# Moving the later low-half subtractions from the Vector engine to GpSimd, with embedding gathers and MLP weight splitting interleaved by step

A Trainium2 kernel in raw Bass, reviewed for correctness before it was run.

## The reference

~~~python
import numpy as np
import jax
import jax.numpy as jnp
def _softmax(x, axis=-1):
    return jax.nn.softmax(x, axis=axis)
def _gelu(x):
    return jax.nn.gelu(x, approximate=True)
def _silu(x):
    return jax.nn.silu(x)
def _sigmoid(x):
    return jax.nn.sigmoid(x)
def _layernorm(x, axis=-1, eps=1e-05):
    m = jnp.mean(x, axis=axis, keepdims=True)
    v = jnp.var(x, axis=axis, keepdims=True)
    return (x - m) / jnp.sqrt(v + eps)
def _scatter_add(tgt, idx, src, axis=0):
    return tgt.at[idx].add(src)
def _segment_sum(src, seg, n):
    return jax.ops.segment_sum(src, seg, n)
kernel_name = 'mk_dlrm_tower_d1_rec_r8_8f5d8a'
def setup_inputs(seed: int=0):
    np.random.seed(seed)
    _w = jnp.asarray
    def _rec_inputs():
        import jax
        import jax.numpy as jnp
        _tk = jax.random.key(seed)
        dense_ctx = jax.random.normal(jax.random.fold_in(_tk, 190), (512, 16), jnp.float32)
        ids = jnp.stack([jax.random.randint(jax.random.fold_in(_tk, 200 + f), (512,), 0, v, jnp.int32) for f, v in enumerate([1000, 1250, 1250, 1250, 125000, 1000, 125000, 125000, 1000, 1250, 1000, 1000, 1000, 1250, 1250, 12500, 1250, 12500, 12500, 1000, 1000, 12500, 1250, 1000, 1250, 1000, 12500, 1000, 1250, 12500, 12500, 1250, 1250, 1000, 1000, 1000, 1250, 1250, 1000, 1250])], axis=1)
        tbl_0 = 0.05 * jax.random.normal(jax.random.fold_in(_tk, 500 + 0), (1000, 64), jnp.float32)
        tbl_1 = 0.05 * jax.random.normal(jax.random.fold_in(_tk, 500 + 1), (1250, 64), jnp.float32)
        tbl_2 = 0.05 * jax.random.normal(jax.random.fold_in(_tk, 500 + 2), (1250, 64), jnp.float32)
        tbl_3 = 0.05 * jax.random.normal(jax.random.fold_in(_tk, 500 + 3), (1250, 64), jnp.float32)
        tbl_4 = 0.05 * jax.random.normal(jax.random.fold_in(_tk, 500 + 4), (125000, 64), jnp.float32)
        tbl_5 = 0.05 * jax.random.normal(jax.random.fold_in(_tk, 500 + 5), (1000, 64), jnp.float32)
        tbl_6 = 0.05 * jax.random.normal(jax.random.fold_in(_tk, 500 + 6), (125000, 64), jnp.float32)
        tbl_7 = 0.05 * jax.random.normal(jax.random.fold_in(_tk, 500 + 7), (125000, 64), jnp.float32)
        tbl_8 = 0.05 * jax.random.normal(jax.random.fold_in(_tk, 500 + 8), (1000, 64), jnp.float32)
        tbl_9 = 0.05 * jax.random.normal(jax.random.fold_in(_tk, 500 + 9), (1250, 64), jnp.float32)
        tbl_10 = 0.05 * jax.random.normal(jax.random.fold_in(_tk, 500 + 10), (1000, 64), jnp.float32)
        tbl_11 = 0.05 * jax.random.normal(jax.random.fold_in(_tk, 500 + 11), (1000, 64), jnp.float32)
        tbl_12 = 0.05 * jax.random.normal(jax.random.fold_in(_tk, 500 + 12), (1000, 64), jnp.float32)
        tbl_13 = 0.05 * jax.random.normal(jax.random.fold_in(_tk, 500 + 13), (1250, 64), jnp.float32)
        tbl_14 = 0.05 * jax.random.normal(jax.random.fold_in(_tk, 500 + 14), (1250, 64), jnp.float32)
        tbl_15 = 0.05 * jax.random.normal(jax.random.fold_in(_tk, 500 + 15), (12500, 64), jnp.float32)
        tbl_16 = 0.05 * jax.random.normal(jax.random.fold_in(_tk, 500 + 16), (1250, 64), jnp.float32)
        tbl_17 = 0.05 * jax.random.normal(jax.random.fold_in(_tk, 500 + 17), (12500, 64), jnp.float32)
        tbl_18 = 0.05 * jax.random.normal(jax.random.fold_in(_tk, 500 + 18), (12500, 64), jnp.float32)
        tbl_19 = 0.05 * jax.random.normal(jax.random.fold_in(_tk, 500 + 19), (1000, 64), jnp.float32)
        tbl_20 = 0.05 * jax.random.normal(jax.random.fold_in(_tk, 500 + 20), (1000, 64), jnp.float32)
        tbl_21 = 0.05 * jax.random.normal(jax.random.fold_in(_tk, 500 + 21), (12500, 64), jnp.float32)
        tbl_22 = 0.05 * jax.random.normal(jax.random.fold_in(_tk, 500 + 22), (1250, 64), jnp.float32)
        tbl_23 = 0.05 * jax.random.normal(jax.random.fold_in(_tk, 500 + 23), (1000, 64), jnp.float32)
        tbl_24 = 0.05 * jax.random.normal(jax.random.fold_in(_tk, 500 + 24), (1250, 64), jnp.float32)
        tbl_25 = 0.05 * jax.random.normal(jax.random.fold_in(_tk, 500 + 25), (1000, 64), jnp.float32)
        tbl_26 = 0.05 * jax.random.normal(jax.random.fold_in(_tk, 500 + 26), (12500, 64), jnp.float32)
        tbl_27 = 0.05 * jax.random.normal(jax.random.fold_in(_tk, 500 + 27), (1000, 64), jnp.float32)
        tbl_28 = 0.05 * jax.random.normal(jax.random.fold_in(_tk, 500 + 28), (1250, 64), jnp.float32)
        tbl_29 = 0.05 * jax.random.normal(jax.random.fold_in(_tk, 500 + 29), (12500, 64), jnp.float32)
        tbl_30 = 0.05 * jax.random.normal(jax.random.fold_in(_tk, 500 + 30), (12500, 64), jnp.float32)
        tbl_31 = 0.05 * jax.random.normal(jax.random.fold_in(_tk, 500 + 31), (1250, 64), jnp.float32)
        tbl_32 = 0.05 * jax.random.normal(jax.random.fold_in(_tk, 500 + 32), (1250, 64), jnp.float32)
        tbl_33 = 0.05 * jax.random.normal(jax.random.fold_in(_tk, 500 + 33), (1000, 64), jnp.float32)
        tbl_34 = 0.05 * jax.random.normal(jax.random.fold_in(_tk, 500 + 34), (1000, 64), jnp.float32)
        tbl_35 = 0.05 * jax.random.normal(jax.random.fold_in(_tk, 500 + 35), (1000, 64), jnp.float32)
        tbl_36 = 0.05 * jax.random.normal(jax.random.fold_in(_tk, 500 + 36), (1250, 64), jnp.float32)
        tbl_37 = 0.05 * jax.random.normal(jax.random.fold_in(_tk, 500 + 37), (1250, 64), jnp.float32)
        tbl_38 = 0.05 * jax.random.normal(jax.random.fold_in(_tk, 500 + 38), (1000, 64), jnp.float32)
        tbl_39 = 0.05 * jax.random.normal(jax.random.fold_in(_tk, 500 + 39), (1250, 64), jnp.float32)
        _rk = jax.random.fold_in(_tk, 7)
        W_top1 = 0.0354441 * jax.random.normal(jax.random.fold_in(_tk, 801), (796, 512), jnp.float32)
        W_top2 = 0.0441942 * jax.random.normal(jax.random.fold_in(_tk, 802), (512, 256), jnp.float32)
        W_top3 = 0.0625 * jax.random.normal(jax.random.fold_in(_tk, 803), (256, 1), jnp.float32)
        b_top1 = jnp.zeros((512,), jnp.float32)
        b_top2 = jnp.zeros((256,), jnp.float32)
        return (dense_ctx, ids, tbl_0, tbl_1, tbl_2, tbl_3, tbl_4, tbl_5, tbl_6, tbl_7, tbl_8, tbl_9, tbl_10, tbl_11, tbl_12, tbl_13, tbl_14, tbl_15, tbl_16, tbl_17, tbl_18, tbl_19, tbl_20, tbl_21, tbl_22, tbl_23, tbl_24, tbl_25, tbl_26, tbl_27, tbl_28, tbl_29, tbl_30, tbl_31, tbl_32, tbl_33, tbl_34, tbl_35, tbl_36, tbl_37, tbl_38, tbl_39, W_top1, b_top1, W_top2, b_top2, W_top3)
    dense_ctx, ids, tbl_0, tbl_1, tbl_2, tbl_3, tbl_4, tbl_5, tbl_6, tbl_7, tbl_8, tbl_9, tbl_10, tbl_11, tbl_12, tbl_13, tbl_14, tbl_15, tbl_16, tbl_17, tbl_18, tbl_19, tbl_20, tbl_21, tbl_22, tbl_23, tbl_24, tbl_25, tbl_26, tbl_27, tbl_28, tbl_29, tbl_30, tbl_31, tbl_32, tbl_33, tbl_34, tbl_35, tbl_36, tbl_37, tbl_38, tbl_39, W_top1, b_top1, W_top2, b_top2, W_top3 = _rec_inputs()
    def _L0_rec_setup():
        import jax, jax.numpy as jnp
        import numpy as np
        B, N, E = (1024, 40, 64)
        P = N * (N - 1) // 2
        def _pair_indices(n):
            row, col = ([], [])
            for i in range(n - 1):
                for j in range(i + 1, n):
                    row.append(i)
                    col.append(j)
            return (np.asarray(row), np.asarray(col))
        key = jax.random.key(seed)
        k1, k2 = jax.random.split(key)
        inputs = jax.random.normal(k1, (B, N, E), dtype=jnp.float32)
        std = float(np.sqrt(2.0 / (E + E)))
        param = jax.random.normal(k2, (E, P, E), dtype=jnp.float32) * std
        return {'inputs': inputs, 'param': param}
    _L0_rec_all = _L0_rec_setup()
    _L0_rec_in = {k: v for k, v in _L0_rec_all.items() if k in ('param',)}
    del _L0_rec_all
    return {'dense_ctx': dense_ctx, 'ids': ids, 'tbl_0': tbl_0, 'tbl_1': tbl_1, 'tbl_2': tbl_2, 'tbl_3': tbl_3, 'tbl_4': tbl_4, 'tbl_5': tbl_5, 'tbl_6': tbl_6, 'tbl_7': tbl_7, 'tbl_8': tbl_8, 'tbl_9': tbl_9, 'tbl_10': tbl_10, 'tbl_11': tbl_11, 'tbl_12': tbl_12, 'tbl_13': tbl_13, 'tbl_14': tbl_14, 'tbl_15': tbl_15, 'tbl_16': tbl_16, 'tbl_17': tbl_17, 'tbl_18': tbl_18, 'tbl_19': tbl_19, 'tbl_20': tbl_20, 'tbl_21': tbl_21, 'tbl_22': tbl_22, 'tbl_23': tbl_23, 'tbl_24': tbl_24, 'tbl_25': tbl_25, 'tbl_26': tbl_26, 'tbl_27': tbl_27, 'tbl_28': tbl_28, 'tbl_29': tbl_29, 'tbl_30': tbl_30, 'tbl_31': tbl_31, 'tbl_32': tbl_32, 'tbl_33': tbl_33, 'tbl_34': tbl_34, 'tbl_35': tbl_35, 'tbl_36': tbl_36, 'tbl_37': tbl_37, 'tbl_38': tbl_38, 'tbl_39': tbl_39, 'W_top1': W_top1, 'b_top1': b_top1, 'W_top2': W_top2, 'b_top2': b_top2, 'W_top3': W_top3, 'L0_rec_param': _L0_rec_in['param']}
def reference(dense_ctx, ids, tbl_0, tbl_1, tbl_2, tbl_3, tbl_4, tbl_5, tbl_6, tbl_7, tbl_8, tbl_9, tbl_10, tbl_11, tbl_12, tbl_13, tbl_14, tbl_15, tbl_16, tbl_17, tbl_18, tbl_19, tbl_20, tbl_21, tbl_22, tbl_23, tbl_24, tbl_25, tbl_26, tbl_27, tbl_28, tbl_29, tbl_30, tbl_31, tbl_32, tbl_33, tbl_34, tbl_35, tbl_36, tbl_37, tbl_38, tbl_39, W_top1, b_top1, W_top2, b_top2, W_top3, L0_rec_param):
    import jax
    import jax.numpy as jnp
    def _L0_rec_ref(inputs, param):
        import jax, jax.numpy as jnp
        import numpy as np
        B, N, E = (1024, 40, 64)
        P = N * (N - 1) // 2
        def _pair_indices(n):
            row, col = ([], [])
            for i in range(n - 1):
                for j in range(i + 1, n):
                    row.append(i)
                    col.append(j)
            return (np.asarray(row), np.asarray(col))
        n = inputs.shape[1]
        rowidx, colidx = _pair_indices(n)
        p = inputs[:, rowidx]
        q = inputs[:, colidx]
        out = jnp.einsum('bie,fie,bif->bi', p, param, q)
        return out[:, None, :]
    e = jnp.stack([tbl_0[ids[:, 0]], tbl_1[ids[:, 1]], tbl_2[ids[:, 2]], tbl_3[ids[:, 3]], tbl_4[ids[:, 4]], tbl_5[ids[:, 5]], tbl_6[ids[:, 6]], tbl_7[ids[:, 7]], tbl_8[ids[:, 8]], tbl_9[ids[:, 9]], tbl_10[ids[:, 10]], tbl_11[ids[:, 11]], tbl_12[ids[:, 12]], tbl_13[ids[:, 13]], tbl_14[ids[:, 14]], tbl_15[ids[:, 15]], tbl_16[ids[:, 16]], tbl_17[ids[:, 17]], tbl_18[ids[:, 18]], tbl_19[ids[:, 19]], tbl_20[ids[:, 20]], tbl_21[ids[:, 21]], tbl_22[ids[:, 22]], tbl_23[ids[:, 23]], tbl_24[ids[:, 24]], tbl_25[ids[:, 25]], tbl_26[ids[:, 26]], tbl_27[ids[:, 27]], tbl_28[ids[:, 28]], tbl_29[ids[:, 29]], tbl_30[ids[:, 30]], tbl_31[ids[:, 31]], tbl_32[ids[:, 32]], tbl_33[ids[:, 33]], tbl_34[ids[:, 34]], tbl_35[ids[:, 35]], tbl_36[ids[:, 36]], tbl_37[ids[:, 37]], tbl_38[ids[:, 38]], tbl_39[ids[:, 39]]], axis=1)
    z = _L0_rec_ref(e, L0_rec_param)
    z = z.reshape(z.shape[0], -1)
    h = jnp.concatenate([z, dense_ctx], axis=1)
    h = jnp.maximum(h @ W_top1 + b_top1, 0.0)
    h = jnp.maximum(h @ W_top2 + b_top2, 0.0)
    y = h @ W_top3
    return y
_drawn_inputs = setup_inputs
def setup_inputs(seed=0):
    import zlib
    import numpy as np
    out = dict(_drawn_inputs(seed))
    spreads = {'b_top1': (0.0, 0.1), 'b_top2': (0.0, 0.1)}
    factors = {}
    for name, (base, spread) in spreads.items():
        noise = np.random.default_rng([zlib.crc32(name.encode()), seed]).standard_normal(out[name].shape)
        drawn = base * np.exp(spread * noise) if base else spread * noise
        out[name] = jnp.asarray(drawn.astype(out[name].dtype))
    for name, factor in factors.items():
        out[name] = (out[name] * factor).astype(out[name].dtype)
    return out
~~~

## The kernel before

This version passed the check below.

~~~python
from contextlib import ExitStack
import concourse.bass as bass
from concourse import mybir
P = 128
BATCH = 512
TABLES = 40
EMB = 64
DENSE = 16
HID1 = 512
HID2 = 256
BLOCKS = TABLES // 2
ROWBLKS = BATCH // P
QUAD = 32
F32 = mybir.dt.float32
F32R = mybir.dt.float32r
I32 = mybir.dt.int32
ALU = mybir.AluOpType
ACT = mybir.ActivationFunctionType
def plan_steps():
    steps, ends = [], []
    for m in range(BLOCKS):
        steps += [("cross", m, j) for j in range(m)]
        if m % 2:
            steps.append(("diag", m - 1, m))
        ends.append(len(steps))
    return steps, ends
def tile_pairs():
    tiles = []
    for kind, m, j in plan_steps()[0]:
        if kind == "cross":
            tiles += [((2 * j, c), (2 * j + 1, c)) for c in (2 * m, 2 * m + 1)]
        else:
            tiles += [((2 * k, 2 * k + 1), None) for k in (m, j)]
    return tiles
STEPS, BLOCK_END = plan_steps()
NSTEPS = len(STEPS)
CHUNK = 5
CHUNKS = NSTEPS // CHUNK
BATCH_STEPS = 2
ZTILES = 2 * P // QUAD * QUAD // 4
ZSTEPS = ZTILES // 2
ZCHUNKS = -(-NSTEPS // ZSTEPS)
DENSE_ROW = 8
def z_row(tile, odd):
    chunk, at = divmod(tile, ZTILES)
    return chunk * P + (at % 4) * QUAD + 2 * (at // 4) + odd
RAW_SLOTS = 2
W_SLOTS = 3
X_SLOTS = 3
V_SLOTS = 3
PROD_SLOTS = 6
BLOCK_LEAD = 8
ROW_SLOTS = 4
def block_prep_at():
    at = {0: [0, 1]}
    for m in range(1, BLOCKS - 1):
        at.setdefault(max(BLOCK_END[m - 1], BLOCK_END[m] - BLOCK_LEAD), []).append(m + 1)
    return at
def chunk_prep_at():
    at = {0: [0, 1]}
    for k in range(2, CHUNKS):
        at.setdefault(CHUNK * (k - 2) + 1, []).append(k)
    return at
def dlrm_tower(nc, dense_t, ids, tables, weights, w1, b1, w2, b2, w3, ident_in, out):
    assert NSTEPS % CHUNK == 0 and NSTEPS % BATCH_STEPS == 0
    prep_block, prep_chunk = block_prep_at(), chunk_prep_at()
    K1 = ZCHUNKS
    K2 = HID1 // P
    K3 = HID2 // P
    SPLIT_MLP_AT = 2 * NSTEPS // 3
    SPLIT_MLP_EVERY = 5
    with ExitStack() as ctx:
        def sb(name, shape, dt):
            return ctx.enter_context(nc.sbuf_tensor(name, shape, dt))
        def sem(name):
            return ctx.enter_context(nc.semaphore(name))
        ident = sb("ident", [P, P + 2 * QUAD], F32)
        selector = sb("selector", [P, 2 * QUAD], F32)
        ids_sb = sb("ids_sb", [P, ROWBLKS, TABLES], I32)
        rows = sb("rows", [P, ROW_SLOTS, ROWBLKS, 2, EMB], F32)
        x_t = sb("x_t", [P, BLOCKS, BATCH], F32)
        x_split = sb("x_split", [P, 2, 2, BATCH], F32R)
        x_dup = sb("x_dup", [P, X_SLOTS, 2, 2, BATCH], F32R)
        raw = sb("raw", [P, RAW_SLOTS, CHUNK * P], F32)
        w_high = sb("w_high", [P, 2, CHUNK * P], F32R)
        w_low = sb("w_low", [P, 2, CHUNK * P], F32R)
        w_st = sb("w_st", [P, W_SLOTS, 2, CHUNK * P], F32R)
        prod = sb("prod", [P, PROD_SLOTS, 2, BATCH], F32)
        z_high = sb("z_high", [P, K1, BATCH], F32R)
        z_low = sb("z_low", [P, K1, BATCH], F32R)
        w3_sb = sb("w3_sb", [P, K3], F32)
        b1_sb = sb("b1_sb", [P, K2], F32)
        b2_sb = sb("b2_sb", [P, K3], F32)
        dense_sb = sb("dense_sb", [DENSE, BATCH], F32)
        w1_raw = sb("w1_raw", [P, HID1], F32)
        w1_high = sb("w1_high", [P, K1, HID1], F32R)
        w1_low = sb("w1_low", [P, K1, HID1], F32R)
        w2_raw = sb("w2_raw", [P, HID2], F32)
        w2_high = sb("w2_high", [P, K2, HID2], F32R)
        w2_low = sb("w2_low", [P, K2, HID2], F32R)
        h1 = prod[:, 0:2, :, :].rearrange("p a b n -> p (a b) n")
        h1_high = x_dup[:, 0, :, :, :].rearrange("p a b n -> p (a b) n")
        h1_low = x_dup[:, 1, :, :, :].rearrange("p a b n -> p (a b) n")
        h2 = prod[:, 4, :, :]
        y_sb = prod[0:1, 5, 0, :]
        v_ps = ctx.enter_context(nc.psum_tensor("v_ps", [P, V_SLOTS, 2, BATCH], F32))
        z_ps = ctx.enter_context(nc.psum_tensor("z_ps", [P, BATCH], F32))
        t_ps = ctx.enter_context(nc.psum_tensor("t_ps", [P, BATCH], F32))
        h1_ps = v_ps[:, 0:2, :, :].rearrange("p a b n -> p (a b) n")
        h2_ps = v_ps[:, 2, :, :]
        y_ps = t_ps[0:1, :]
        consts_loaded = sem("consts_loaded")
        ids_loaded = sem("ids_loaded")
        mlp_loaded = sem("mlp_loaded")
        w1_loaded = sem("w1_loaded")
        w2_loaded = sem("w2_loaded")
        gathered = [sem(f"gathered{m}") for m in range(BLOCKS)]
        transposed = sem("transposed")
        x_copied = sem("x_copied")
        x_low_done = sem("x_low_done")
        x_dup_moved = [sem(f"x_dup_moved{i}") for i in range(X_SLOTS)]
        raw_loaded = [sem(f"raw_loaded{i}") for i in range(RAW_SLOTS)]
        w_high_done = sem("w_high_done")
        w_st_high = sem("w_st_high")
        w_low_done = sem("w_low_done")
        w_low_moved = [sem(f"w_low_moved{i}") for i in range(W_SLOTS)]
        v_done = sem("v_done")
        prod_done = sem("prod_done")
        reduced = sem("reduced")
        z_high_done = sem("z_high_done")
        z_low_done = sem("z_low_done")
        w1_high_done = sem("w1_high_done")
        w1_low_done = sem("w1_low_done")
        w2_high_done = sem("w2_high_done")
        w2_low_done = sem("w2_low_done")
        h1_summed = sem("h1_summed")
        h1_done = sem("h1_done")
        h1_high_done = sem("h1_high_done")
        h1_low_done = sem("h1_low_done")
        h2_summed = sem("h2_summed")
        h2_done = sem("h2_done")
        y_summed = sem("y_summed")
        y_done = sem("y_done")
        y_stored = sem("y_stored")
        block = ctx.enter_context(nc.Block())
        def selector_at(tile):
            first = QUAD - 1 - 2 * (tile % ZTILES // 4)
            return selector[:, first:first + QUAD]
        def blocks_before(t):
            return sum(len(v) for at, v in prep_block.items() if at <= t)
        @block.sync
        def _(sp):
            sp.dma_start(ids_sb[:, :, :], ids.rearrange("(k p) c -> p k c", p=P)).then_inc(ids_loaded, 16)
            sp.dma_start(ident[:, :], ident_in[:, 0:P + 2 * QUAD]).then_inc(consts_loaded, 16)
            sp.dma_start(selector[:, :], ident_in[:, P + 2 * QUAD:]).then_inc(consts_loaded, 16)
            sp.dma_start(dense_sb[:, :], dense_t).then_inc(consts_loaded, 16)
            def load_raw(k):
                if k >= RAW_SLOTS:
                    sp.wait_ge(w_high_done, k - RAW_SLOTS + 1)
                    sp.wait_ge(w_st_high, 2 * (k - RAW_SLOTS + 1))
                    sp.wait_ge(w_low_done, k - RAW_SLOTS + 1)
                sp.dma_start(raw[:, k % RAW_SLOTS, :], weights[:, k * CHUNK * P:(k + 1) * CHUNK * P]) \
                    .then_inc(raw_loaded[k % RAW_SLOTS], 16)
            def move_low(k):
                sp.wait_ge(w_low_done, k + 1)
                if k >= W_SLOTS:
                    sp.wait_ge(v_done, CHUNK * (k - W_SLOTS + 1))
                sp.dma_start(w_st[EMB:P, k % W_SLOTS, 0, :].bitcast(F32), w_low[0:EMB, k % 2, :].bitcast(F32)) \
                    .then_inc(w_low_moved[k % W_SLOTS], 16)
                sp.dma_start(w_st[0:EMB, k % W_SLOTS, 1, :].bitcast(F32), w_low[EMB:P, k % 2, :].bitcast(F32)) \
                    .then_inc(w_low_moved[k % W_SLOTS], 16)
            def duplicate(m):
                sp.wait_ge(x_copied, 2 * (m + 1))
                sp.wait_ge(x_low_done, m + 1)
                if m >= X_SLOTS:
                    sp.wait_ge(v_done, BLOCK_END[(m - X_SLOTS) | 1])
                for half in range(2):
                    for table in range(2):
                        sp.dma_start(x_dup[half * EMB:(half + 1) * EMB, m % X_SLOTS, table, :, :].bitcast(F32),
                                     x_split[table * EMB:(table + 1) * EMB, m % 2, :, :].bitcast(F32)) \
                            .then_inc(x_dup_moved[m % X_SLOTS], 16)
            for k in range(RAW_SLOTS):
                load_raw(k)
            for t in range(NSTEPS):
                for k in prep_chunk.get(t, []):
                    move_low(k)
                    if k + 1 >= RAW_SLOTS and k + 1 < CHUNKS:
                        load_raw(k + 1)
                for m in prep_block.get(t, []):
                    duplicate(m)
                if t == CHUNK:
                    sp.dma_start(b1_sb[:, :], b1).then_inc(mlp_loaded, 16)
                    sp.dma_start(b2_sb[:, :], b2).then_inc(mlp_loaded, 16)
                    sp.dma_start(w3_sb[:, :], w3).then_inc(mlp_loaded, 16)
            sp.wait_ge(y_done, 1)
            sp.dma_start(out, y_sb).then_inc(y_stored, 16)
            sp.wait_ge(y_stored, 16)
        @block.gpsimd
        def _(pool):
            def split_mlp_weights():
                for k in range(K1):
                    if k >= 1:
                        pool.wait_ge(w1_low_done, k)
                    nc.gpsimd.dma_start(w1_raw[:, :], w1[k * P:(k + 1) * P, :]).then_inc(w1_loaded, 16)
                    pool.wait_ge(w1_high_done, k + 1)
                    nc.gpsimd.tensor_tensor(w1_low[:, k, :], w1_raw[:, :], w1_high[:, k, :],
                                            ALU.subtract).then_inc(w1_low_done, 1)
                for k in range(K2):
                    if k >= 1:
                        pool.wait_ge(w2_low_done, k)
                    nc.gpsimd.dma_start(w2_raw[:, :], w2[k * P:(k + 1) * P, :]).then_inc(w2_loaded, 16)
                    pool.wait_ge(w2_high_done, k + 1)
                    nc.gpsimd.tensor_tensor(w2_low[:, k, :], w2_raw[:, :], w2_high[:, k, :],
                                            ALU.subtract).then_inc(w2_low_done, 1)
            pool.wait_ge(ids_loaded, 16)
            for c in range(TABLES):
                m = c // 2
                if c % 2 == 0 and m >= ROW_SLOTS:
                    pool.wait_ge(transposed, m - ROW_SLOTS + 1)
                for k in range(ROWBLKS):
                    pool.indirect_dma_start(
                        rows[:, m % ROW_SLOTS, k, c % 2, :], None, tables[c],
                        bass.IndirectOffsetOnAxis(ap=ids_sb[:, k, c:c + 1], axis=0),
                    ).then_inc(gathered[m], 16)
            split_mlp_weights()
        @block.scalar
        def _(act):
            def split_chunk(k):
                act.wait_ge(raw_loaded[k % RAW_SLOTS], 16 * (k // RAW_SLOTS + 1))
                if k >= 2:
                    act.wait_ge(w_low_done, k - 1)
                nc.scalar.activation(w_high[:, k % 2, :], raw[:, k % RAW_SLOTS, :], ACT.Copy) \
                    .then_inc(w_high_done, 1)
                if k >= W_SLOTS:
                    act.wait_ge(v_done, CHUNK * (k - W_SLOTS + 1))
                for tile in range(2):
                    half = slice(tile * EMB, (tile + 1) * EMB)
                    nc.scalar.activation(w_st[half, k % W_SLOTS, tile, :], raw[half, k % RAW_SLOTS, :],
                                         ACT.Copy).then_inc(w_st_high, 1)
            def copy_block(m):
                act.wait_ge(transposed, m + 1)
                nc.scalar.activation(x_t[:, m, :], t_ps[:, :], ACT.Copy).then_inc(x_copied, 1)
                if m >= 2:
                    act.wait_ge(x_dup_moved[(m - 2) % X_SLOTS], 64 * ((m - 2) // X_SLOTS + 1))
                    act.wait_ge(x_low_done, m - 1)
                nc.scalar.activation(x_split[:, m % 2, 0, :], t_ps[:, :], ACT.Copy).then_inc(x_copied, 1)
            def z_chunk(n):
                act.wait_ge(reduced, min((n + 1) * ZSTEPS, NSTEPS) // BATCH_STEPS)
                nc.scalar.activation(z_high[:, n, :], z_ps[:, :], ACT.Copy).then_inc(z_high_done, 1)
            for t in range(NSTEPS):
                for k in prep_chunk.get(t, []):
                    split_chunk(k)
                for m in prep_block.get(t, []):
                    copy_block(m)
                if t >= ZSTEPS + 4 and (t - 4) % ZSTEPS == 0:
                    z_chunk((t - 4) // ZSTEPS - 1)
                k, rest = divmod(t - SPLIT_MLP_AT, SPLIT_MLP_EVERY)
                if rest == 0 and 0 <= k < K1:
                    act.wait_ge(w1_loaded, 16 * (k + 1))
                    nc.scalar.activation(w1_high[:, k, :], w1_raw[:, :], ACT.Copy).then_inc(w1_high_done, 1)
                k -= K1
                if rest == 0 and 0 <= k < K2:
                    act.wait_ge(w2_loaded, 16 * (k + 1))
                    nc.scalar.activation(w2_high[:, k, :], w2_raw[:, :], ACT.Copy).then_inc(w2_high_done, 1)
            z_chunk(ZCHUNKS - 1)
            act.wait_ge(mlp_loaded, 48)
            for i in range(K2):
                act.wait_ge(h1_summed, i + 1)
                nc.scalar.activation(h1[:, i, :], h1_ps[:, i, :], ACT.Relu, bias=b1_sb[:, i:i + 1]) \
                    .then_inc(h1_done, 1)
                nc.scalar.activation(h1_high[:, i, :], h1_ps[:, i, :], ACT.Relu, bias=b1_sb[:, i:i + 1]) \
                    .then_inc(h1_high_done, 1)
            for i in range(K3):
                act.wait_ge(h2_summed, i + 1)
                nc.scalar.activation(h2[:, i, :], h2_ps[:, i, :], ACT.Relu, bias=b2_sb[:, i:i + 1]) \
                    .then_inc(h2_done, 1)
            act.wait_ge(y_summed, 1)
            nc.scalar.activation(y_sb, y_ps, ACT.Copy).then_inc(y_done, 1)
        @block.vector
        def _(dve):
            def low_chunk(k):
                dve.wait_ge(w_high_done, k + 1)
                if k >= 2:
                    dve.wait_ge(w_low_moved[(k - 2) % W_SLOTS], 32 * ((k - 2) // W_SLOTS + 1))
                nc.vector.tensor_tensor(w_low[:, k % 2, :], raw[:, k % RAW_SLOTS, :], w_high[:, k % 2, :],
                                        ALU.subtract).then_inc(w_low_done, 1)
            def low_block(m):
                dve.wait_ge(x_copied, 2 * (m + 1))
                if m >= 2:
                    dve.wait_ge(x_dup_moved[(m - 2) % X_SLOTS], 64 * ((m - 2) // X_SLOTS + 1))
                nc.vector.tensor_tensor(x_split[:, m % 2, 1, :], x_t[:, m, :], x_split[:, m % 2, 0, :],
                                        ALU.subtract).then_inc(x_low_done, 1)
            def z_chunk(n):
                dve.wait_ge(z_high_done, n + 1)
                nc.vector.tensor_tensor(z_low[:, n, :], z_ps[:, :], z_high[:, n, :], ALU.subtract) \
                    .then_inc(z_low_done, 1)
            def multiply(t):
                kind, m, j = STEPS[t]
                dve.wait_ge(v_done, t + 1)
                if t >= PROD_SLOTS:
                    dve.wait_ge(reduced, (t - PROD_SLOTS) // BATCH_STEPS + 1)
                if kind == "cross":
                    x = x_t[:, j, :].unsqueeze(1).to_broadcast([P, 2, BATCH])
                else:
                    x = x_t[:, m:m + 2, :]
                nc.vector.tensor_tensor(prod[:, t % PROD_SLOTS, :, :], v_ps[:, t % V_SLOTS, :, :], x,
                                        ALU.mult).then_inc(prod_done, 1)
            for t in range(NSTEPS):
                for k in prep_chunk.get(t, []):
                    low_chunk(k)
                for m in prep_block.get(t, []):
                    low_block(m)
                if t >= ZSTEPS + 4 and (t - 4) % ZSTEPS == 0:
                    z_chunk((t - 4) // ZSTEPS - 1)
                multiply(t)
            z_chunk(ZCHUNKS - 1)
            for i in range(K2):
                dve.wait_ge(h1_done, i + 1)
                dve.wait_ge(h1_high_done, i + 1)
                nc.vector.tensor_tensor(h1_low[:, i, :], h1[:, i, :], h1_high[:, i, :], ALU.subtract) \
                    .then_inc(h1_low_done, 1)
        @block.tensor
        def _(pe):
            def transpose_block(m):
                pe.wait_ge(gathered[m], 16 * 2 * ROWBLKS)
                if m >= 1:
                    pe.wait_ge(x_copied, 2 * m)
                for k in range(ROWBLKS):
                    last = nc.tensor.transpose(
                        t_ps[:, k * P:(k + 1) * P],
                        rows[:, m % ROW_SLOTS, k, :, :].rearrange("p c e -> p (c e)"),
                        ident[:, QUAD:QUAD + P])
                last.then_inc(transposed, 1)
            def bilinear(t):
                kind, m, j = STEPS[t]
                k, at = divmod(t, CHUNK)
                if at == 0:
                    pe.wait_ge(w_st_high, 2 * (k + 1))
                    pe.wait_ge(w_low_moved[k % W_SLOTS], 32 * (k // W_SLOTS + 1))
                newest = max(m, j)
                pe.wait_ge(x_dup_moved[newest % X_SLOTS], 64 * (newest // X_SLOTS + 1))
                if t >= V_SLOTS:
                    pe.wait_ge(prod_done, t - V_SLOTS + 1)
                for tile in range(2):
                    blk, table = (m, tile) if kind == "cross" else ((m, j)[tile], 1)
                    for part in range(2):
                        last = nc.tensor.matmul(
                            v_ps[:, t % V_SLOTS, tile, :],
                            w_st[:, k % W_SLOTS, tile, at * P:(at + 1) * P],
                            x_dup[:, blk % X_SLOTS, table, part, :],
                            start=(part == 0), stop=(part == 1))
                last.then_inc(v_done, 1)
            def reduce_batch(n):
                t0 = n * BATCH_STEPS
                chunk = t0 // ZSTEPS
                pe.wait_ge(prod_done, t0 + BATCH_STEPS)
                if t0 % ZSTEPS == 0 and chunk >= 1:
                    pe.wait_ge(z_high_done, chunk)
                    pe.wait_ge(z_low_done, chunk)
                last_of_chunk = t0 % ZSTEPS == ZSTEPS - BATCH_STEPS or t0 == NSTEPS - BATCH_STEPS
                for i in range(2 * BATCH_STEPS):
                    step, tile = t0 + i // 2, 2 * t0 + i
                    quad = tile % 4
                    ends = last_of_chunk and not (quad == 0 and t0 == NSTEPS - BATCH_STEPS)
                    last = nc.tensor.matmul(z_ps[quad * QUAD:(quad + 1) * QUAD, :], selector_at(tile),
                                            prod[:, step % PROD_SLOTS, i % 2, :],
                                            start=(t0 % ZSTEPS == 0), stop=ends)
                if t0 == NSTEPS - BATCH_STEPS:
                    last = nc.tensor.matmul(z_ps[0:QUAD, :],
                                            ident[0:DENSE, QUAD - DENSE_ROW:2 * QUAD - DENSE_ROW],
                                            dense_sb[:, :], start=False, stop=True)
                last.then_inc(reduced, 1)
            pe.wait_ge(consts_loaded, 48)
            for t in range(NSTEPS):
                for m in prep_block.get(t, []):
                    transpose_block(m)
                bilinear(t)
                if t >= V_SLOTS and (t - V_SLOTS) % BATCH_STEPS == BATCH_STEPS - 1:
                    reduce_batch((t - V_SLOTS) // BATCH_STEPS)
            for n in range((NSTEPS - 1 - V_SLOTS - BATCH_STEPS + 1) // BATCH_STEPS + 1, NSTEPS // BATCH_STEPS):
                reduce_batch(n)
            def layer(out_ps, w_hi, w_lo, in_hi, in_lo, chunks, in_ready, summed):
                for n in range(chunks):
                    if in_ready is not None:
                        in_ready(n)
                    for p, (w, x) in enumerate(((w_hi, in_hi), (w_lo, in_hi), (w_hi, in_lo))):
                        last = nc.tensor.matmul(out_ps, w(n), x(n), start=(n == 0 and p == 0),
                                                stop=(n == chunks - 1 and p == 2))
                last.then_inc(summed, 1)
            pe.wait_ge(prod_done, NSTEPS)
            pe.wait_ge(w1_high_done, K1)
            pe.wait_ge(w1_low_done, K1)
            def z_ready(n):
                pe.wait_ge(z_high_done, n + 1)
                pe.wait_ge(z_low_done, n + 1)
            def h1_ready(n):
                pe.wait_ge(h1_high_done, n + 1)
                pe.wait_ge(h1_low_done, n + 1)
            for i in range(K2):
                cols = slice(i * P, (i + 1) * P)
                layer(h1_ps[:, i, :], lambda n: w1_high[:, n, cols], lambda n: w1_low[:, n, cols],
                      lambda n: z_high[:, n, :], lambda n: z_low[:, n, :], K1, z_ready if i == 0 else None,
                      h1_summed)
            pe.wait_ge(w2_high_done, K2)
            pe.wait_ge(w2_low_done, K2)
            for i in range(K3):
                cols = slice(i * P, (i + 1) * P)
                layer(h2_ps[:, i, :], lambda n: w2_high[:, n, cols], lambda n: w2_low[:, n, cols],
                      lambda n: h1_high[:, n, :], lambda n: h1_low[:, n, :], K2, h1_ready if i == 0 else None,
                      h2_summed)
            pe.wait_ge(mlp_loaded, 48)
            pe.wait_ge(x_copied, 2 * BLOCKS)
            for n in range(K3):
                pe.wait_ge(h2_done, n + 1)
                last = nc.tensor.matmul(y_ps, w3_sb[:, n:n + 1], h2[:, n, :], start=(n == 0),
                                        stop=(n == K3 - 1))
            last.then_inc(y_summed, 1)
def kernel(**inputs):
    import numpy as np
    import concourse.bacc as bacc
    from concourse.bass_utils import run_bass_kernel_spmd
    pair_of = {}
    for r in range(TABLES - 1):
        for c in range(r + 1, TABLES):
            pair_of[(r, c)] = len(pair_of)
    tiles = tile_pairs()
    param = np.asarray(inputs["L0_rec_param"])
    npairs = param.shape[1]
    order = np.array([[npairs if rc is None else pair_of[rc] for rc in t] for t in tiles])
    padded = np.concatenate([param, np.zeros((EMB, 1, EMB), param.dtype)], axis=1)
    weights = padded[:, order.reshape(NSTEPS, 2, 2), :]
    weights = np.ascontiguousarray(weights.transpose(2, 0, 1, 3, 4).reshape(P, NSTEPS * P))
    w_top1 = np.asarray(inputs["W_top1"])
    w1 = np.zeros((ZCHUNKS * P, HID1), w_top1.dtype)
    for t, pairs in enumerate(tiles):
        for odd, rc in enumerate(pairs):
            if rc is not None:
                w1[z_row(t, odd)] = w_top1[pair_of[rc]]
    dense_at = (ZCHUNKS - 1) * P + DENSE_ROW
    w1[dense_at:dense_at + DENSE] = w_top1[npairs:]
    consts = np.zeros((P, P + 4 * QUAD), np.float32)
    consts[:, QUAD:QUAD + P] = np.eye(P, dtype=np.float32)
    consts[0:EMB, P + 2 * QUAD + QUAD - 1] = 1.0
    consts[EMB:P, P + 2 * QUAD + QUAD] = 1.0
    arrays = {
        "dense_t": np.ascontiguousarray(np.asarray(inputs["dense_ctx"]).T),
        "ids": np.ascontiguousarray(inputs["ids"]),
        "weights": weights,
        "w1": w1,
        "b1": np.ascontiguousarray(np.asarray(inputs["b_top1"]).reshape(-1, P).T),
        "w2": np.ascontiguousarray(inputs["W_top2"]),
        "b2": np.ascontiguousarray(np.asarray(inputs["b_top2"]).reshape(-1, P).T),
        "w3": np.ascontiguousarray(np.asarray(inputs["W_top3"]).reshape(-1, P).T),
        "consts": consts,
    }
    for c in range(TABLES):
        arrays[f"tbl_{c}"] = np.ascontiguousarray(inputs[f"tbl_{c}"])
    nc = bacc.Bacc("TRN2", target_bir_lowering=False, num_devices=1)
    dram = {name: nc.dram_tensor(name, a.shape, mybir.dt.from_np(a.dtype), kind="ExternalInput").ap()
            for name, a in arrays.items()}
    y = nc.dram_tensor("y", (1, BATCH), F32, kind="ExternalOutput").ap()
    dlrm_tower(nc, dram["dense_t"], dram["ids"], [dram[f"tbl_{c}"] for c in range(TABLES)], dram["weights"],
               dram["w1"], dram["b1"], dram["w2"], dram["b2"], dram["w3"], dram["consts"], y)
    result = run_bass_kernel_spmd(nc, [arrays], core_ids=[0])
    return result.results[0]["y"].reshape(BATCH, 1)
~~~

## The change

The Vector engine has a multiply at every one of the 200 steps and also computed the float32r remainders of weight chunks and embedding blocks. From step 60 on, those remainder subtractions move to GpSimd, which by then has issued most of its gathers. The last gathers are spread at two a step, once their row slots are due to be free, and the MLP weight splits take fixed steps shared with the Scalar engine. The subtraction helpers become engine-neutral, so both engines use the same waits and semaphores.

~~~diff
--- before.py
+++ after.py
@@ -49,8 +49,10 @@
 X_SLOTS = 3
 V_SLOTS = 3
 PROD_SLOTS = 6
 BLOCK_LEAD = 8
+POOL_FROM = 60
+GATHERS_A_STEP = 2
 ROW_SLOTS = 4
 def block_prep_at():
     at = {0: [0, 1]}
     for m in range(1, BLOCKS - 1):
@@ -60,16 +62,29 @@
     at = {0: [0, 1]}
     for k in range(2, CHUNKS):
         at.setdefault(CHUNK * (k - 2) + 1, []).append(k)
     return at
+def gather_after():
+    ready = {m: t for t, v in block_prep_at().items() for m in v}
+    free_at = [0 if m < ROW_SLOTS else ready[m - ROW_SLOTS] for m in range(BLOCKS)]
+    queue = [(m, table, k) for m in range(BLOCKS) for table in range(2) for k in range(ROWBLKS)]
+    first = [q for q in queue if free_at[q[0]] < POOL_FROM]
+    queue = queue[len(first):]
+    at = {POOL_FROM - 1: first}
+    for t in range(POOL_FROM, NSTEPS):
+        now = [q for q in queue[:GATHERS_A_STEP] if free_at[q[0]] < t]
+        queue = queue[len(now):]
+        at[t] = now
+    assert not queue
+    return at
 def dlrm_tower(nc, dense_t, ids, tables, weights, w1, b1, w2, b2, w3, ident_in, out):
     assert NSTEPS % CHUNK == 0 and NSTEPS % BATCH_STEPS == 0
     prep_block, prep_chunk = block_prep_at(), chunk_prep_at()
     K1 = ZCHUNKS
     K2 = HID1 // P
     K3 = HID2 // P
-    SPLIT_MLP_AT = 2 * NSTEPS // 3
-    SPLIT_MLP_EVERY = 5
+    mlp_parts = [(1, k) for k in range(K1)] + [(2, k) for k in range(K2)]
+    split_mlp_at = {2 * NSTEPS // 3 + 5 * i: part for i, part in enumerate(mlp_parts)}
     with ExitStack() as ctx:
         def sb(name, shape, dt):
             return ctx.enter_context(nc.sbuf_tensor(name, shape, dt))
         def sem(name):
@@ -145,10 +160,20 @@
         block = ctx.enter_context(nc.Block())
         def selector_at(tile):
             first = QUAD - 1 - 2 * (tile % ZTILES // 4)
             return selector[:, first:first + QUAD]
-        def blocks_before(t):
-            return sum(len(v) for at, v in prep_block.items() if at <= t)
+        def low_chunk(eng, k):
+            eng.wait_ge(w_high_done, k + 1)
+            if k >= 2:
+                eng.wait_ge(w_low_moved[(k - 2) % W_SLOTS], 32 * ((k - 2) // W_SLOTS + 1))
+            eng.tensor_tensor(w_low[:, k % 2, :], raw[:, k % RAW_SLOTS, :], w_high[:, k % 2, :],
+                              ALU.subtract).then_inc(w_low_done, 1)
+        def low_block(eng, m):
+            eng.wait_ge(x_copied, 2 * (m + 1))
+            if m >= 2:
+                eng.wait_ge(x_dup_moved[(m - 2) % X_SLOTS], 64 * ((m - 2) // X_SLOTS + 1))
+            eng.tensor_tensor(x_split[:, m % 2, 1, :], x_t[:, m, :], x_split[:, m % 2, 0, :],
+                              ALU.subtract).then_inc(x_low_done, 1)
         @block.sync
         def _(sp):
             sp.dma_start(ids_sb[:, :, :], ids.rearrange("(k p) c -> p k c", p=P)).then_inc(ids_loaded, 16)
             sp.dma_start(ident[:, :], ident_in[:, 0:P + 2 * QUAD]).then_inc(consts_loaded, 16)
@@ -196,34 +221,36 @@
             sp.dma_start(out, y_sb).then_inc(y_stored, 16)
             sp.wait_ge(y_stored, 16)
         @block.gpsimd
         def _(pool):
-            def split_mlp_weights():
-                for k in range(K1):
-                    if k >= 1:
-                        pool.wait_ge(w1_low_done, k)
-                    nc.gpsimd.dma_start(w1_raw[:, :], w1[k * P:(k + 1) * P, :]).then_inc(w1_loaded, 16)
-                    pool.wait_ge(w1_high_done, k + 1)
-                    nc.gpsimd.tensor_tensor(w1_low[:, k, :], w1_raw[:, :], w1_high[:, k, :],
-                                            ALU.subtract).then_inc(w1_low_done, 1)
-                for k in range(K2):
-                    if k >= 1:
-                        pool.wait_ge(w2_low_done, k)
-                    nc.gpsimd.dma_start(w2_raw[:, :], w2[k * P:(k + 1) * P, :]).then_inc(w2_loaded, 16)
-                    pool.wait_ge(w2_high_done, k + 1)
-                    nc.gpsimd.tensor_tensor(w2_low[:, k, :], w2_raw[:, :], w2_high[:, k, :],
-                                            ALU.subtract).then_inc(w2_low_done, 1)
+            def split_mlp_weights(part):
+                layer, k = part
+                src, sb_raw, loaded, high, low, high_done, low_done = (
+                    (w1, w1_raw, w1_loaded, w1_high, w1_low, w1_high_done, w1_low_done) if layer == 1 else
+                    (w2, w2_raw, w2_loaded, w2_high, w2_low, w2_high_done, w2_low_done))
+                if k >= 1:
+                    pool.wait_ge(low_done, k)
+                pool.dma_start(sb_raw[:, :], src[k * P:(k + 1) * P, :]).then_inc(loaded, 16)
+                pool.wait_ge(high_done, k + 1)
+                pool.tensor_tensor(low[:, k, :], sb_raw[:, :], high[:, k, :], ALU.subtract) \
+                    .then_inc(low_done, 1)
             pool.wait_ge(ids_loaded, 16)
-            for c in range(TABLES):
-                m = c // 2
-                if c % 2 == 0 and m >= ROW_SLOTS:
-                    pool.wait_ge(transposed, m - ROW_SLOTS + 1)
-                for k in range(ROWBLKS):
+            for t, gathers in gather_after().items():
+                if t >= POOL_FROM:
+                    for k in prep_chunk.get(t, []):
+                        low_chunk(pool, k)
+                    for m in prep_block.get(t, []):
+                        low_block(pool, m)
+                for m, table, k in gathers:
+                    if m >= ROW_SLOTS and table == 0 and k == 0:
+                        pool.wait_ge(transposed, m - ROW_SLOTS + 1)
+                    c = 2 * m + table
                     pool.indirect_dma_start(
-                        rows[:, m % ROW_SLOTS, k, c % 2, :], None, tables[c],
+                        rows[:, m % ROW_SLOTS, k, table, :], None, tables[c],
                         bass.IndirectOffsetOnAxis(ap=ids_sb[:, k, c:c + 1], axis=0),
                     ).then_inc(gathered[m], 16)
-            split_mlp_weights()
+                if t in split_mlp_at:
+                    split_mlp_weights(split_mlp_at[t])
         @block.scalar
         def _(act):
             def split_chunk(k):
                 act.wait_ge(raw_loaded[k % RAW_SLOTS], 16 * (k // RAW_SLOTS + 1))
@@ -253,14 +280,13 @@
                 for m in prep_block.get(t, []):
                     copy_block(m)
                 if t >= ZSTEPS + 4 and (t - 4) % ZSTEPS == 0:
                     z_chunk((t - 4) // ZSTEPS - 1)
-                k, rest = divmod(t - SPLIT_MLP_AT, SPLIT_MLP_EVERY)
-                if rest == 0 and 0 <= k < K1:
+                layer, k = split_mlp_at.get(t, (0, 0))
+                if layer == 1:
                     act.wait_ge(w1_loaded, 16 * (k + 1))
                     nc.scalar.activation(w1_high[:, k, :], w1_raw[:, :], ACT.Copy).then_inc(w1_high_done, 1)
-                k -= K1
-                if rest == 0 and 0 <= k < K2:
+                if layer == 2:
                     act.wait_ge(w2_loaded, 16 * (k + 1))
                     nc.scalar.activation(w2_high[:, k, :], w2_raw[:, :], ACT.Copy).then_inc(w2_high_done, 1)
             z_chunk(ZCHUNKS - 1)
             act.wait_ge(mlp_loaded, 48)
@@ -277,20 +303,8 @@
             act.wait_ge(y_summed, 1)
             nc.scalar.activation(y_sb, y_ps, ACT.Copy).then_inc(y_done, 1)
         @block.vector
         def _(dve):
-            def low_chunk(k):
-                dve.wait_ge(w_high_done, k + 1)
-                if k >= 2:
-                    dve.wait_ge(w_low_moved[(k - 2) % W_SLOTS], 32 * ((k - 2) // W_SLOTS + 1))
-                nc.vector.tensor_tensor(w_low[:, k % 2, :], raw[:, k % RAW_SLOTS, :], w_high[:, k % 2, :],
-                                        ALU.subtract).then_inc(w_low_done, 1)
-            def low_block(m):
-                dve.wait_ge(x_copied, 2 * (m + 1))
-                if m >= 2:
-                    dve.wait_ge(x_dup_moved[(m - 2) % X_SLOTS], 64 * ((m - 2) // X_SLOTS + 1))
-                nc.vector.tensor_tensor(x_split[:, m % 2, 1, :], x_t[:, m, :], x_split[:, m % 2, 0, :],
-                                        ALU.subtract).then_inc(x_low_done, 1)
             def z_chunk(n):
                 dve.wait_ge(z_high_done, n + 1)
                 nc.vector.tensor_tensor(z_low[:, n, :], z_ps[:, :], z_high[:, n, :], ALU.subtract) \
                     .then_inc(z_low_done, 1)
@@ -305,12 +319,13 @@
                     x = x_t[:, m:m + 2, :]
                 nc.vector.tensor_tensor(prod[:, t % PROD_SLOTS, :, :], v_ps[:, t % V_SLOTS, :, :], x,
                                         ALU.mult).then_inc(prod_done, 1)
             for t in range(NSTEPS):
-                for k in prep_chunk.get(t, []):
-                    low_chunk(k)
-                for m in prep_block.get(t, []):
-                    low_block(m)
+                if t < POOL_FROM:
+                    for k in prep_chunk.get(t, []):
+                        low_chunk(dve, k)
+                    for m in prep_block.get(t, []):
+                        low_block(dve, m)
                 if t >= ZSTEPS + 4 and (t - 4) % ZSTEPS == 0:
                     z_chunk((t - 4) // ZSTEPS - 1)
                 multiply(t)
             z_chunk(ZCHUNKS - 1)
~~~

## The check

The check is the build for the chip, then a run in the instruction-level simulator with its race detector on. The run must end, and the outputs must be finite and agree with the reference within bounds. The ways it can end:

A. it passes
B. a data race: two accesses to the same memory (SBUF, PSUM or DRAM) that nothing orders, a PSUM bank conflict among them
C. a semaphore race: a wait that different increments can meet, or an increment or clear that is not ordered with a wait and can change what the wait sees
D. deadlock or hang: instructions wait on each other for ever, whether the build finds the cycle, the simulator stops, or the run times out
E. NaN or inf turns up in an output or on the way
F. wrong values: finite, but they differ from the reference by more than the check allows
G. a read of memory that was never written or still holds another tile's data, or an access out of bounds
H. the build refuses the kernel: no space, an operand or instruction that the hardware rules do not allow, or a check of the builder such as low-precision accumulation
I. the chip stops the program with an error

## The review, before the run

**Schedule.** `NSTEPS` is 200 and `CHUNKS` is 40. Blocks 11, 12 and 13 are prepared at steps 52, 64 and 76; chunks 13 and 14 at steps 56 and 61. So DVE keeps chunks 0–13 and blocks 0–11, and Pool takes chunks 14–39 and blocks 12–19. Each is done exactly once.

**Least trusted place: one counter, two incrementing engines.** If Pool's first increment could overtake DVE's last one, a threshold would be met by the wrong producer.

- `w_low_done`: Pool's chunk 14 waits `w_high_done >= 15`. ACT's own wait there is only `w_low_done >= 13`, which does not cover chunk 13. However, ACT also waits for raw chunk 14. SP issues `load_raw(14)` directly after `move_low(13)`, which waits `w_low_done >= 14`. DVE's 14th increment therefore precedes Pool's 15th.
- `x_low_done`: Pool's block 12 waits `x_copied >= 26`. ACT's `copy_block(12)` waits only `x_low_done >= 11`, so block 11 is again not covered directly. It also waits `transposed >= 13`. PE transposes block 12 at step 64, after `bilinear(60)`, whose newest block is 11. That step waits `x_dup_moved[2] >= 256`, and SP issued that copy after `x_low_done >= 12`. This one is ordered too.

**Ordering that DVE lost.** Its `x_copied` wait used to cover `multiply`'s reads of `x_t`. From step 60, `multiply(t)` waits `v_done >= t + 1`. PE reached that only after `x_dup_moved` for the newest block, and SP issued those copies after `x_copied >= 2 * (m + 1)`. That covers every j below m and both blocks of a diagonal step.

**Buffer reuse across the handover.**
- `w_low`: chunk 14 overwrites slot 0 after `w_low_moved[0] >= 160`, the end of chunk 12's copies.
- `raw` and `w_high`: reloads wait on `w_low_done`, which counts Pool's reads.
- `x_split` part 1: block 12 waits `x_dup_moved[1] >= 256`, block 10's copies. Part 0 is protected by ACT's waits on `x_dup_moved` and `x_low_done`.
- Pool never reads what Pool computed, so the lack of a barrier between Q7 cores (the Trainium skill, "GPSIMD Engine Reference") does not bite. `w1_raw` and `w2_raw` are reloaded after `pool.wait_ge(low_done, k)`.

**Gathers.** The first list holds blocks 0–15, 128 gathers; its last wait is `transposed >= 12`, met by PE at step 52. Blocks 16–19 go at steps 65–68, 77–80, 91–94 and 105–108. They wait for transposes at steps 64, 76, 90 and 104. PE needs those rows at 120, 136, 154 and 172. All 160 are issued, so `assert not queue` holds. The wait only at `table == 0 and k == 0` suffices because the queue is block-major.

**Deadlock.** Pool at step t waits for ACT or PE at step t or earlier and for older SP copies. SP at t waits for Pool at t. From chunk 2 on, PE reads chunks prepared at least nine steps earlier, for example chunk 14 at step 70 against 61. The MLP parts fall at 133, 138, …, 183 on both Pool and ACT: Pool issues the load, ACT waits for it and writes the high part, then Pool subtracts. ACT at 133 needs Pool through 133, which needs ACT only through 131 apart from that handshake. No cycle appears.

**MLP counts.** Seven W1 and four W2 parts match PE's waits on `K1` and `K2`. Their order is the same on both engines.

**Build and numerics.** Pool already did float32 minus float32r subtractions into float32r for the MLP weights. The moved operands are all in SBUF, with the same dtypes and layouts as before. Allocations and semaphore totals are unchanged. PSUM use, start flags and weight order are untouched.

The remaining doubt is a builder or detector rule stricter than the happens-before order traced here.

A 91%, B 2%, C 3%, D 2%, E 0%, F 1%, G 0%, H 1%, I 0%

Forecast: A

## The result

The version passed the check.

## Which parts matter

Each of these was run through the same check:

- the change without its part at lines 200 to 225 (from `def split_mlp_weights():`) of the kernel before: deadlocked ("DeadlockException: Deadlock detected! / simulate(): machine quiescent with 6 timeline(s) still parked — deadlock: /   core 0 I-1202: parked on SemWait { wait: SyncWait { sync_type: semaphore, id: 132, ant_name: Some("raw_loaded1"), wait_mode: sem_ge_imm, wait_value: Some(128), wait_reg: None }, receive_overhead_ns: 4 }")
- the change without its part at lines 281 to 312 (from `def low_chunk(k):`) of the kernel before: failed with a data race ("RaceCondition: Single-core race (core 0) / WRITE(w_low) without proper synchronization with prior op WRITE(w_low) which is Pool instruction #134, but this WRITE is only synchronized with Pool instructions through #4. / Prior Instruction I-911 :  PL TensorTensor wait:S[w_low_moved0]>=160 out=[dt.float32r@w_low_set:[[1280, 128], [1, 640]]] in=[dt.float32@raw_set:[[1280, 128], [1, 640]], dt.float32r@w_high_set:[[1280, 128], [1, 640]]] op=AluOpType.subtract  update:S[w_low_done]++1")

## Why

The change rests on three things: each remainder is computed by exactly one engine, each shared counter is raised in order across the handover, and Pool's single queue never places a far-off wait in front of work that others need sooner.

**One engine per remainder.** DVE's chunk and block subtractions now run under `if t < POOL_FROM:` and Pool's under `if t >= POOL_FROM:`, both over the same `prep_chunk` and `prep_block`. Two runs with a part left out decide this.

- With the old Pool part, nobody subtracts chunk 14 or later. In code order, SP at step 61 runs `move_low(14)`, which waits `w_low_done` for 15, and only afterwards issues `load_raw(15)`. ACT at step 66 waits `raw_loaded[1]` for 16 × 8 = 128, the printed wait. ACT waits for SP, and SP waits for an increment that no engine makes.
- With the old DVE part, both engines subtract chunk 14. The printed Pool instruction waits `w_low_moved0` for 160, which is chunk 14's wait (32 × (12 // 3 + 1)). The detector found another write of `w_low` not ordered with it.

No preparation falls on step 60 itself (the nearest are 56 and 61, and 52 and 64), so an off-by-one at that boundary would do no harm.

**The counters at the handover.** `w_low_done` and `x_low_done` are each raised by DVE first and Pool afterwards.

- For chunks, Pool's subtraction of chunk 14 needs ACT's copy, which needs `load_raw(14)`. SP issues that load after `move_low(13)`, whose line `sp.wait_ge(w_low_done, k + 1)` waits for DVE's 14th increment.
- For blocks, Pool's block 12 needs ACT's copies, which need PE's transpose at step 64. PE ran `bilinear(60)` before that, and it waits for the copies of block 11. SP issued those after `sp.wait_ge(x_low_done, m + 1)`.

The second chain depends on where the handover lies. With `POOL_FROM = 20`, DVE would keep block 7 (step 18) and Pool would start with block 8 (step 24). PE transposes block 8 ahead of `bilinear(24)`, the first step that waits for block 7's copies, so this chain would be missing. Another path would still give the order: `bilinear(23)` waits `prod_done` for 21, and DVE issues block 7's subtraction before `multiply(18)`. That was not run.

**Ordering that DVE gave up.** DVE no longer waits for `x_copied` after step 60, yet `multiply` reads `x_t`. Its wait `dve.wait_ge(v_done, t + 1)` still reaches ACT's copy: PE waited on `x_dup_moved` for the newest block, and SP started those DMAs after `sp.wait_ge(x_copied, 2 * (m + 1))`.

**Pool's order.** From chunk 2 on, chunk k is prepared at step 5(k − 2) + 1 and first used by PE at 5k, nine steps later. Blocks 16 to 19 are gathered from steps 65, 77, 91 and 105, each one step after the transpose that frees their row slots.

The older order, every gather first, would put block 17's wait for `transposed` at 14 (PE step 76) ahead of chunk 14's subtraction. PE needs that chunk at step 70, so Pool and PE would wait for each other. That was not run.

The MLP parts need the same care. ACT would stop at step 133 on `w1_loaded` if Pool issued the loads only after its last chunk, while Pool's chunk 29 (step 136) needs ACT beyond 133. The shared `split_mlp_at` puts both sides at the same step. The all-at-the-end order was not run either.

**What is not settled.** The runs remove whole parts. No run moves `POOL_FROM`, drops a single wait or changes the order of the gathers alone, so the two handover chains rest on the passing run and on the trace.

## On a chip

The pass leaves open whether the move saves time: the Trainium skill's "GPSIMD Engine Reference" measures a two-input float32 add as about twice as slow on GpSimd as on the Vector engine. Nothing shown says whether a chip's GpSimd rounds its float32r output as the simulator does, though the earlier kernel already relied on this for the MLP weights.

## The review in hindsight

The forecast was right. The deciding step was to distrust "one counter, two incrementing engines" and to trace each handover to a line: "SP issues `load_raw(14)` directly after `move_low(13)`" for chunks, and `bilinear(60)` with block 11's copies for blocks. It also saw that DVE had lost its `x_copied` wait and found the replacement through `v_done`.

"Each is done exactly once" is the claim that both runs with a part left out support: leaving Pool's share undone deadlocks, and doing it twice races on `w_low`.

One limit is worth adding. The block chain was shown for the handover at step 60 and not marked as depending on that constant (with an earlier handover the order may have to come from `prod_done` instead), whereas the chunk chain holds from chunk 2 on, because `load_raw(k + 1)` follows `move_low(k)` from k = 1.

## What to carry to other kernels

When work moves from one engine to another partway through a loop, check that the two step ranges neither leave a gap nor overlap: here removing one side gave a deadlock and doubling the work gave a data race. Where both engines raise one semaphore, trace the first increment of the new engine back to the last one of the old. List the waits that the old engine executed with the moved work, and find what now orders its remaining reads.
